# A change to a kernel

A Trainium2 kernel in raw Bass. Each change is traced through the code before it is run; then its result is given, and at the end why.

## The inputs

The reference program's inputs, by name, type and shape:

~~~text
x: float32 [8, 512, 256]
ctx_1024: float32 [8, 512, 256]
mask_BxS2_bf1: bool [8, 512]
L0_attn_W_q: float32 [256, 256]
L0_attn_W_k: float32 [256, 256]
L0_attn_W_v: float32 [256, 256]
L0_attn_W_g: float32 [256, 256]
L0_attn_W_o: float32 [256, 256]
L0_attn_log_decay: float32 [256]
L0_xattn_Wq: float32 [256, 1024]
L0_xattn_bq: float32 [1024]
L0_xattn_Wk: float32 [256, 1024]
L0_xattn_bk: float32 [1024]
L0_xattn_Wv: float32 [256, 1024]
L0_xattn_bv: float32 [1024]
L0_xattn_Wo: float32 [1024, 256]
L0_xattn_bo: float32 [256]
L0_ffn_fast_b: float32 [16, 16]
L0_ffn_w_fc: float32 [1024, 256]
L0_ffn_w_proj: float32 [256, 1024]
L0_ffn_u: float32 [1024, 16]
L0_ffn_v: float32 [16, 256]
L0_ffn_gate: float32 []
~~~

## The kernel

This version passes the check below. Parts that the changes do not touch are left out, as marked.

~~~python
from contextlib import ExitStack
import concourse.bass as bass
from concourse import mybir
ACT = mybir.ActivationFunctionType
ALU = mybir.AluOpType
AX = mybir.AxisListType
F32 = mybir.dt.float32
F32R = mybir.dt.float32r
BF16 = mybir.dt.bfloat16
U8 = mybir.dt.uint8
P = 128
B, T, D = 8, 512, 256
DK = D // P
NT = T // P
CHUNK = 32
HEADS, DH = 16, 64
HD = HEADS * DH
PAIRS = HEADS // 2
HID = 1024
HK = HID // P
RANK = 16
EPS = 1e-5
MASKED = -1e30
LOWEST = -3e38
SCALE = DH ** -0.5
def split_matmul(pe, out, terms):
    n = len(terms)
    for i, (lh, ll, rh, rl) in enumerate(terms):
        pe.matmul(out, lh, rh, start=(i == 0), stop=False)
        pe.matmul(out, lh, rl, start=False, stop=False)
        mm = pe.matmul(out, ll, rh, start=False, stop=(i == n - 1))
    return mm
def full_matmul(pe, out, terms):
    for i, (l, r) in enumerate(terms):
        mm = pe.matmul(out, l, r, start=(i == 0), stop=(i == len(terms) - 1))
    return mm
def f32(ap):
    return ap.bitcast(F32)
def batch_cols(dram, b):
# ... lines 40 to 42 left out
    return v[bass.ds(b, 1)].rearrange("b p k t -> (b p) k t")
def row_of(dram, b):
    return dram[b:b + 1, :] if isinstance(b, int) else dram[bass.ds(b, 1), :]
def decoder_layer(nc, a, out):
    x1_dram = nc.dram_tensor("x1_scratch", [D, B * T], F32, kind="Internal").ap()
    y2_dram = nc.dram_tensor("y2_scratch", [D, B * T], F32, kind="Internal").ap()
    with ExitStack() as whole:
        def sb(ctx, name, shape, dt):
            return ctx.enter_context(nc.sbuf_tensor(name, shape, dt))
# ... lines 52 to 58 stand in the diff
        c["pscale"] = sb(whole, "pscale", [P, DK], F32)
        c["y2"] = sb(whole, "y2_c", [P, DK, T], F32)
        ps = whole.enter_context(nc.psum_tensor("ps", [P, 8, T], F32))
        with ExitStack() as attention:
            for w in ("wq", "wk", "wv"):
# ... lines 64 to 66 left out
            c["wo"] = sb(attention, "wo", [P, PAIRS, D], F32)
            c["bq"] = sb(attention, "bq", [P, PAIRS], F32)
            c["bk"] = sb(attention, "bk", [P, PAIRS], F32)
            c["bo"] = sb(attention, "bo", [P, DK], F32)
            c["bv"] = sb(attention, "bv", [P, 2, PAIRS], F32)
# ... lines 72 to 77 left out
def linear_attention_phase(nc, ctx, sb, a, c, ps, x1_dram):
    def sem(name):
        return ctx.enter_context(nc.semaphore("a_" + name))
# ... lines 81 to 91 left out
    x = sb(ctx, "x_in", [P, 2, DK, T], F32)
    x_hi = sb(ctx, "x_hi", [P, 2, DK, T], F32R)
    x_lo = sb(ctx, "x_lo", [P, 2, DK, T], F32R)
# ... lines 95 to 114 left out
    scale = sb(ctx, "scale", [P, HID], F32)
# ... lines 116 to 118 left out
    qk_in, gate_w_in = sem("qk_in"), sem("gate_w_in")
    consts_in, w_in, vec_in, stage_in = sem("consts_in"), sem("w_in"), sem("vec_in"), sem("stage_in")
    setup, decay_in, sig_done = sem("setup"), sem("decay_in"), sem("sig_done")
    pow_step, m_ps, w_split = sem("pow_step"), sem("m_ps"), sem("w_split")
    stage_split, next_in = sem("stage_split"), sem("next_in")
    x_in, x_split = [sem("x_in_even"), sem("x_in_odd")], sem("x_split")
    qm_ps, qm_out, g_ps, g_out = sem("qm_ps"), sem("qm_out"), sem("g_ps"), sem("g_out")
    v_ps, v_out, s_ps, s_out = sem("v_ps"), sem("v_out"), sem("s_ps"), sem("s_out")
    o_ps, gate_used, og_split = sem("o_ps"), sem("gate_used"), sem("og_split")
# ... lines 128 to 136 left out
    QO, G, VY, S, ST = ps[:, 0:2, :], ps[:, 2:4, :], ps[:, 4:6, :], ps[:, 6, :], ps[:, 7, :]
    with nc.Block() as block:
# ... lines 139 to 226 left out
            def values(b):
                for n in range(2):
                    act.wait_ge(v_ps, 2 * b + n + 1)
                    act.activation(v[:, 2 * n:2 * n + 2], VY[:, n].rearrange("p (t n) -> p t n", n=D),
                                   ACT.Copy).then_inc(v_out, 1)
# ... lines 232 to 257 left out
            def split_x(b, par):
                dve.wait_ge(x_in[par], 8 * (b - par) + 16)
                if not (isinstance(b, int) and b < 2):
                    dve.wait_ge(qm_ps, 2 * b - 2)
                dve.tensor_copy(x_hi[:, par], x[:, par]).then_inc(x_split, 1)
                dve.wait_ge(x_split, 2 * b + 1)
                dve.tensor_tensor(x_lo[:, par], x[:, par], f32(x_hi[:, par]), ALU.subtract).then_inc(x_split, 1)
# ... lines 265 to 280 left out
            dve.tensor_copy(c["ident"][:], ident_f[:]).then_inc(setup, 1)
# ... lines 282 to 401 left out
        def _(pe):
# ... lines 403 to 408 left out
            def project(bank, w, r_hi, r_lo, m):
                return split_matmul(pe, bank, [(w_hi[w][:, k, m * P:(m + 1) * P], w_lo[w][:, k, m * P:(m + 1) * P],
                                                r_hi[:, k], r_lo[:, k]) for k in range(DK)])
            def queries(b, par):
                if not (isinstance(b, int) and b == 0):
                    pe.wait_ge(gate_used, b)
                for m in range(DK):
                    project(QO[:, m], "M", x_hi[:, par], x_lo[:, par], m).then_inc(qm_ps, 1)
# ... lines 417 to 436 left out
            def values(b, par, tiles):
                if not (isinstance(b, int) and b == 0):
                    pe.wait_ge(y_out, 2 * b)
                vb = VY.rearrange("p a (t n) -> p (a t) n", n=D)
                for t in tiles:
                    mm = full_matmul(pe, vb[:, t], [(x[:, par, k, t * P:(t + 1) * P], wv[:, k, :]) for k in range(DK)])
                    if t % 2:
                        mm.then_inc(v_ps, 1)
            def scores(b, par):
# ... lines 446 to 451 left out
                mm.then_inc(s_ps, 1)
            def attend(b):
                pe.wait_ge(s_out, b + 1)
                pe.wait_ge(v_out, 2 * b + 2)
                for m in range(DK):
# ... lines 457 to 459 left out
                    mm.then_inc(o_ps, 1)
# ... lines 461 to 480 left out
            pe.wait_ge(v_out, 4)
# ... lines 482 to 488 left out
            for m in range(DK):
                mm = pe.matmul(S[:, D + 2 * m:D + 2 * m + 2], psc[:, m * P:(m + 1) * P], c["ones_w"][:, 0:2],
                               start=True, stop=True)
            mm.then_inc(f_ps, 1)
            pe.wait_ge(f_mid, 1)
            pe.wait_ge(gate_used, 2)
            for k, banks in enumerate((QO, VY)):
                for n in range(2):
                    mm = pe.matmul(banks[:, n], mid[:, k * P:(k + 1) * P], uT[:, n * T:(n + 1) * T],
                                   start=True, stop=True)
                mm.then_inc(f_low_ps, 1)
# ... lines 500 to 507 left out
def cross_attention_phase(nc, ctx, sb, a, c, ps, x1_dram, y2_dram):
    def sem(name):
        return ctx.enter_context(nc.semaphore("b_" + name))
    raw_x, raw_c = c["raw"][:, 0], c["raw"][:, 1]
    x_res = sb(ctx, "x_res", [P, DK, T], F32)
    x_hi, x_lo = (sb(ctx, "bx_" + n, [P, DK, T], F32R) for n in ("hi", "lo"))
# ... lines 514 to 550 stand in the diff
        @block.sync
        def _(sp):
            def load(b):
                if not (isinstance(b, int) and b == 0):
# ... lines 555 to 560 stand in the diff
            def load_residual(b):
# ... lines 562 to 575 stand in the diff
            sp.dma_start(c["y2"][:], batch_cols(y2_dram, 0)).then_inc(next_in, 16)
            sp.wait_ge(next_in, 16)
            store(B - 1)
# ... lines 579 to 611 stand in the diff
            batch(B - 1, False, True)
# ... lines 613 to 713 stand in the diff
            batch(B - 1, False, True)
# ... lines 715 to 776 stand in the diff
                dve.wait_ge(res_in, 16 * b + 16)
                if not first:
# ... lines 779 to 826 stand in the diff
        def _(pe):
            def heads(bank, w, r_hi, r_lo, p):
# ... lines 829 to 994 stand in the diff
    w_hi = sb(ctx, "wfc_hi", [P, DK, HID], F32R)
    w_lo = sb(ctx, "wfc_lo", [P, DK, HID], F32R)
    tern = sb(ctx, "tern_r", [P, HK, D], F32R)
    pscale = c["pscale"]
    def sems(*names):
        return [sem(n) for n in names]
    y2 = c["y2"]
# ... lines 1002 to 1005 left out
    x_hi, x_lo = (sb(ctx, "cx_" + n, [P, 2, DK, T], F32R) for n in ("hi", "lo"))
# ... lines 1007 to 1020 left out
    x_split, h_ps, relu_out, hi_out, rr_out, lo_out, p_ps, y3_out = sems(
# ... lines 1022 to 1024 left out
    OUT = ps[:, 5:7, :]
    def both(tile):
        return tile[:].rearrange("p (o t) -> p o t", o=1).to_broadcast([P, DK, T])
    with nc.Block() as block:
        @block.sync
        def _(sp):
            def load(b):
                sp.dma_start(y2[:], batch_cols(y2_dram, b)).then_inc(y_in, 16)
# ... lines 1033 to 1047 left out
        def _(pool):
            pool.tensor_copy(tern[:], c["tern"][:]).then_inc(tern_out, 1)
            def batch(b, first):
                for i in range(HK):
                    pool.wait_ge(relu_out, HK * b + i + 1)
                    if not (first and i < RH):
                        pool.wait_ge(lo_out, HK * b + i - RH + 1)
                    n = i % RH
                    pool.tensor_tensor(rr[:, n, :], r[:, n, :], r[:, n, :], ALU.mult).then_inc(rr_out, 1)
# ... lines 1057 to 1235 left out
        def _(pe):
# ... lines 1237 to 1252 left out
            def hidden(b, par, i, first):
                if i == 0:
                    pe.wait_ge(x_split, 2 * b + 2)
# ... lines 1256 to 1258 left out
                split_matmul(pe, HIDDEN[i % RH], [(w_hi[:, k, cols], w_lo[:, k, cols], x_hi[:, par, k],
                                                   x_lo[:, par, k]) for k in range(DK)]).then_inc(h_ps, 1)
            def project(b, m, tiles):
                for k in tiles:
# ... lines 1263 to 1265 left out
                    mm = pe.matmul(OUT[:, m], w, h_lo[:, k, :], start=False, stop=(k == HK - 1))
                if tiles[-1] == HK - 1:
                    mm.then_inc(p_ps, 1)
            def batch(b, par, first, second, last):
# ... lines 1270 to 1303 left out
def kernel(**inputs):
# ... lines 1305 to 1307 left out
    i = {k: np.asarray(v) for k, v in inputs.items()}
    def columns(v):
        return v.reshape(-1, P).T
    key, query = np.arange(P)[:, None], np.arange(P)[None, :]
    diff = query - key
    seen = (diff >= 0) & (key // CHUNK == query // CHUNK)
    bits = np.stack([((diff >> j) & 1) * seen for j in range(5)] + [seen], 1).astype(np.float32)
# ... lines 1315 to 1320 stand in the diff
        "Wq": i["L0_xattn_Wq"], "Wk": i["L0_xattn_Wk"], "Wv": i["L0_xattn_Wv"], "Wo": i["L0_xattn_Wo"],
        "bq": columns(i["L0_xattn_bq"]), "bk": columns(i["L0_xattn_bk"]), "bo": columns(i["L0_xattn_bo"]),
        "bv": columns(i["L0_xattn_bv"]),
        "fast_bT": i["L0_ffn_fast_b"].T, "wfcT": i["L0_ffn_w_fc"].T, "wprojT": i["L0_ffn_w_proj"].T,
        "uT": i["L0_ffn_u"].T, "v": i["L0_ffn_v"], "gate": i["L0_ffn_gate"].reshape(1, 1),
        "ident": np.eye(P, dtype=np.float32), "bits": bits,
# ... lines 1327 to 1337 left out
~~~

## The check

Each version is built for the chip and then run in the instruction-level simulator with its race detector on. The run must end, and the outputs must be finite and agree with the reference within bounds. A version can fail by a data race, a semaphore race, a deadlock, NaN or inf, wrong values, a read of memory that it has not written, or a refusal by the build. The simulator fills memory that was never written with NaN and refuses most reads of bytes that still belong to an earlier tile.

## Change 1, to the kernel above

~~~diff
--- before.py
+++ after.py
@@ -52,7 +52,7 @@
         c = {}
         c["mean_w"] = sb(whole, "mean_w", [P, P], F32)
         c["ones_w"] = sb(whole, "ones_w", [P, P], F32)
-        c["ident"] = sb(whole, "ident", [P, P], BF16)
+        c["ident"] = sb(whole, "ident", [P, P], F32R)
         c["eps"] = sb(whole, "eps", [P, 1], F32)
         c["wfc"] = sb(whole, "wfc", [P, DK, HID], F32)
         c["tern"] = sb(whole, "tern", [P, HK, D], BF16)
@@ -514,37 +514,39 @@
     c_hi, c_lo = (sb(ctx, "bc_" + n, [P, DK, T], F32R) for n in ("hi", "lo"))
     mask_u8 = sb(ctx, "mask_u8", [P, T], U8)
     mask = sb(ctx, "mask", [P, T], F32)
-    q1, q2, k1, k2 = (sb(ctx, n, [P, 2, 2, T], F32R) for n in ("q1", "q2", "k1", "k2"))
+    mcol_u8 = sb(ctx, "mcol_u8", [P, NT], U8)
+    mcol = sb(ctx, "mcol", [P, NT], F32)
+    q_hi, q_lo, k_hi, k_lo = (sb(ctx, n, [P, 2, T], F32R) for n in ("q_hi", "q_lo", "k_hi", "k_lo"))
     v = sb(ctx, "v_b", [P, NT, HD], F32)
-    prob = sb(ctx, "prob", [P, 2, NT * T], F32)
-    half = sb(ctx, "half", [P, 2 * T], F32)
-    acc = sb(ctx, "acc", [P, 2, T], F32)
+    prob = sb(ctx, "prob", [P, NT, 2, T], F32)
+    acc = sb(ctx, "acc", [P, 2, 2, T], F32)
+    pvc = sb(ctx, "pvc", [P, 2, T], F32)
     log_den = sb(ctx, "log_den", [P, T], F32)
     recip0 = sb(ctx, "recip0", [P, T], F32)
-    recip = sb(ctx, "recip", [P, T], F32)
     att = sb(ctx, "att", [P, PAIRS, T], F32)
     y2 = sb(ctx, "y2", [P, DK, T], F32)
     out_bias = sb(ctx, "out_bias", [P, DK], F32)
-    junk = sb(ctx, "junk", [P, NT, T], BF16)
-    mx = sb(ctx, "mx", [P, 2, 2, NT], F32)
-    nm_hi, nm_lo = (sb(ctx, "nm_" + n, [P, 2, 2, NT], BF16) for n in ("hi", "lo"))
-    x_in, ctx_in, mask_in, res_in = sem("x_in"), sem("ctx_in"), sem("mask_in"), sem("res_in")
-    consts, mask_done = sem("consts"), sem("mask_done")
-    x_rounded, x_split = sem("x_rounded"), sem("x_split")
+    junk = sb(ctx, "junk", [P, 2, 2, T], BF16)
+    nmx = sb(ctx, "nmx", [P, NT, P], F32R)
+    shift = sb(ctx, "shift", [P, T], F32R)
+    ones_r = sb(ctx, "ones_r", [P, P], F32R)
+    x_in, ctx_in, mask_in, mcol_in, res_in = (sem(n) for n in ("x_in", "ctx_in", "mask_in", "mcol_in", "res_in"))
+    consts, mask_done, mcol_out = sem("consts"), sem("mask_done"), sem("mcol_out")
+    x_rounded, x_split, c_rounded, c_split = sem("x_rounded"), sem("x_split"), sem("c_rounded"), sem("c_split")
     q_ps, q_hi_out, q_lo_out = sem("q_ps"), sem("q_hi_out"), sem("q_lo_out")
-    k_ps, k_hi_out, k_lo_out, k_mask = sem("k_ps"), sem("k_hi_out"), sem("k_lo_out"), sem("k_mask")
-    smax_ps, smax_out, nm_out = sem("smax_ps"), sem("smax_out"), sem("nm_out")
-    row_ps, row_out = sem("row_ps"), sem("row_out")
-    st_ps, exp_out, pv_ps, acc_out = sem("st_ps"), sem("exp_out"), sem("pv_ps"), sem("acc_out")
+    k_ps, k_hi_out, k_lo_out = sem("k_ps"), sem("k_hi_out"), sem("k_lo_out")
+    smax_ps, nm_out, row_ps, row_out = sem("smax_ps"), sem("nm_out"), sem("row_ps"), sem("row_out")
+    st_ps, exp_out, pv_ps, pvc_out, acc_out = sem("st_ps"), sem("exp_out"), sem("pv_ps"), sem("pvc_out"), sem("acc_out")
     den_ps, log_out, recip0_out = sem("den_ps"), sem("log_out"), sem("recip0_out")
     bias_ps, bias_out, next_in = sem("bias_ps"), sem("bias_out"), sem("next_in")
     newton, att_out = sem("newton"), sem("att_out")
     v_ps, v_out, o_ps, o_out, stored = sem("v_ps"), sem("v_out"), sem("o_ps"), sem("o_out"), sem("stored")
-    PV = ps[:, 4, :]
-    W0, W1, W2 = ps[:, 5, :], ps[:, 6, :], ps[:, 7, :]
     OWN = (slice(0, DH), slice(DH, P))
-    OTHER = (OWN[1], OWN[0])
-    MAX_ROW, MASK_ROW = (DH, 0), (DH + 32, 32)
+    SCORE = (ps[:, 0:2, :], ps[:, 2:4, :])
+    SMAX = (ps[:, 4:6, :], ps[:, 6:8, :])
+    PV, ROW, KEY, QUERY, DEN = ps[:, 0, :], ps[:, 1, :], ps[:, 2, :], ps[:, 6, :], ps[:, 7, :]
+    VAL = (ps[:, 4, :], ps[:, 5, :])
+    OUT = (ps[:, 4, :], ps[:, 7, :])
     def per_pair(b, p):
         return b * PAIRS + p
     with nc.Block() as block:
@@ -555,6 +557,15 @@
                     sp.dma_start(raw_x, batch_cols(x1_dram, b)).then_inc(x_in, 16)
                     sp.dma_start(raw_c, batch_cols(a["cT"], b)).then_inc(ctx_in, 16)
                 sp.dma_start(mask_u8[:], row_of(a["mask"], b).partition_broadcast(P)).then_inc(mask_in, 16)
+                cols = a["mask_cols"][b] if isinstance(b, int) else \
+                    a["mask_cols"][bass.ds(b, 1)].rearrange("b p k -> (b p) k")
+                sp.dma_start(mcol_u8[:], cols).then_inc(mcol_in, 16)
+            def next_load(b):
+                sp.wait_ge(x_split, b)
+                sp.wait_ge(c_split, b)
+                sp.wait_ge(mask_done, b)
+                sp.wait_ge(mcol_out, b)
+                load(b)
             def store(b):
                 sp.wait_ge(o_out, 2 * b + 2)
                 sp.dma_start(batch_cols(y2_dram, b), y2[:]).then_inc(stored, 16)
@@ -562,14 +573,11 @@
                 sp.dma_start(x_res[:], batch_cols(x1_dram, b)).then_inc(res_in, 16)
             load(0)
             load_residual(0)
-            sp.wait_ge(x_split, 2)
-            sp.wait_ge(mask_done, 1)
-            load(1)
+            next_load(1)
             with sp.Fori(1, B - 1) as b:
                 store(b - 1)
                 load_residual(b)
-                sp.wait_ge(mask_done, b + 1)
-                load(b + 1)
+                next_load(b + 1)
             store(B - 2)
             load_residual(B - 1)
             sp.wait_ge(stored, 16 * (B - 2))
@@ -579,33 +587,34 @@
             sp.wait_ge(stored, 16 * B)
         @block.gpsimd
         def _(pool):
-            def add_key_tiles(g, h, first):
-                n = 4 * g + 2 * h
-                pool.wait_ge(exp_out, n + 2)
-                pool.tensor_tensor(half[:], prob[:, h, 0:2 * T], prob[:, h, 2 * T:4 * T],
-                                   ALU.add).then_inc(acc_out, 1)
-                pool.wait_ge(acc_out, n + 1)
-                if not first:
-                    pool.wait_ge(den_ps, g)
-                pool.tensor_tensor(acc[:, h, :], half[:, 0:T], half[:, T:2 * T], ALU.add).then_inc(acc_out, 1)
-                pool.wait_ge(acc_out, n + 2)
-            def split_inputs(b):
-                pool.wait_ge(x_rounded, 2 * b + 1)
+            def add_key_tiles(g, par, kt, first):
+                total = acc[:, par]
+                pool.wait_ge(exp_out, 4 * g + kt + 1)
+                if kt == 1:
+                    if not first:
+                        pool.wait_ge(den_ps, g - 1)
+                    pool.tensor_tensor(total, prob[:, 0], prob[:, 1], ALU.add).then_inc(acc_out, 1)
+                else:
+                    pool.wait_ge(acc_out, 3 * g + kt - 1)
+                    pool.tensor_tensor(total, total, prob[:, kt], ALU.add).then_inc(acc_out, 1)
+            def split_x(b):
+                pool.wait_ge(x_rounded, b + 1)
                 pool.tensor_tensor(x_lo[:], raw_x, f32(x_hi[:]), ALU.subtract).then_inc(x_split, 1)
-                pool.wait_ge(x_rounded, 2 * b + 2)
-                pool.tensor_tensor(c_lo[:], raw_c, f32(c_hi[:]), ALU.subtract).then_inc(x_split, 1)
+            def split_c(b):
+                pool.wait_ge(c_rounded, b + 1)
+                pool.tensor_tensor(c_lo[:], raw_c, f32(c_hi[:]), ALU.subtract).then_inc(c_split, 1)
             def batch(b, first, last):
                 for p in range(PAIRS):
-                    for h in range(2):
-                        add_key_tiles(per_pair(b, p), h, first and p == 0)
+                    g = per_pair(b, p)
+                    add_key_tiles(g, p % 2, 1, first and p < 2)
+                    if p == PAIRS - 2 and not last:
+                        split_x(b + 1)
+                    add_key_tiles(g, p % 2, 2, False)
+                    add_key_tiles(g, p % 2, 3, False)
                     if p == PAIRS - 3 and not last:
-                        split_inputs(b + 1)
-            pool.memset(f32(q2[:]), 0.0).then_inc(consts, 1)
-            pool.memset(f32(k2[:]), 0.0).then_inc(consts, 1)
-            pool.wait_ge(consts, 2)
-            for h in range(2):
-                pool.memset(f32(q2[MASK_ROW[h]:MASK_ROW[h] + 1, :, h, :]), 1.0).then_inc(consts, 1)
-                pool.memset(f32(k2[MAX_ROW[h]:MAX_ROW[h] + 1, :, h, :]), 1.0).then_inc(consts, 1)
+                        split_c(b + 1)
+            pool.memset(f32(nmx[:]), 0.0).then_inc(consts, 1)
+            pool.memset(f32(ones_r[:]), 1.0).then_inc(consts, 1)
             batch(0, True, False)
             with pool.Fori(1, B - 1) as b:
                 batch(b, False, False)
@@ -613,101 +622,86 @@
         @block.scalar
         def _(act):
             act.preload_act_table_set("natural_log_exp_and_others")
-            def exps(g, h, s, first):
-                act.wait_ge(st_ps, 4 * g + 2 * h + s + 1)
-                if not first and s == 0:
-                    act.wait_ge(pv_ps, g)
-                    act.wait_ge(acc_out, 4 * g - 2 + 2 * h)
-                act.activation(prob[:, h, s * 2 * T:(s + 1) * 2 * T], ps[:, 2 * s:2 * s + 2, :], ACT.Exp,
-                               scale=SCALE).then_inc(exp_out, 1)
+            def exps(b, g, i, first):
+                act.wait_ge(st_ps, 4 * g + i + 1)
+                if i == 0:
+                    act.wait_ge(mcol_out, b + 1)
+                if not first:
+                    if i == 0:
+                        act.wait_ge(pv_ps, g)
+                    act.wait_ge(acc_out, 3 * g - 3 + max(i, 1))
+                act.activation(prob[:, i].rearrange("p h t -> p (h t)"), SCORE[i % 2].rearrange("p h t -> p (h t)"),
+                               ACT.Exp, scale=SCALE, bias=mcol[:, i:i + 1]).then_inc(exp_out, 1)
+            def values_copied(g, par, first):
+                act.wait_ge(pv_ps, g + 1)
+                if not first:
+                    act.wait_ge(att_out, g - 1)
+                act.activation(pvc[:, par], PV, ACT.Copy).then_inc(pvc_out, 1)
             def reciprocal_estimate(g, first):
                 act.wait_ge(den_ps, g + 1)
                 if not first:
+                    act.wait_ge(recip0_out, g)
+                act.activation(log_den[:], DEN, ACT.Ln).then_inc(log_out, 1)
+                act.wait_ge(log_out, g + 1)
+                if not first:
                     act.wait_ge(newton, 2 * g)
-                act.activation(log_den[:], W2, ACT.Ln).then_inc(log_out, 1)
-                act.wait_ge(log_out, g + 1)
                 act.activation(recip0[:], log_den[:], ACT.Exp, scale=-1.0).then_inc(recip0_out, 1)
+            def shift_row(g):
+                act.wait_ge(row_ps, g + 1)
+                act.activation(shift[:], ROW, ACT.Copy).then_inc(row_out, 1)
+            def keys_hi(g, p):
+                act.wait_ge(k_ps, g + 1)
+                act.activation(k_hi[:, p % 2], KEY, ACT.Identity, bias=c["bk"][:, p:p + 1]).then_inc(k_hi_out, 1)
             def queries_hi(g, p):
-                par = p % 2
                 act.wait_ge(q_ps, g + 1)
-                for h in range(2):
-                    act.activation(q1[OWN[h], par, h, :], W0[OWN[h], :], ACT.Identity,
-                                   bias=c["bq"][OWN[h], p:p + 1]).then_inc(q_hi_out, 1)
-            def queries_twice(g, p):
-                par = p % 2
-                act.wait_ge(q_hi_out, 4 * g + 2)
-                for h in range(2):
-                    act.activation(q1[OTHER[h], par, h, :], f32(q1[OWN[h], par, h, :]), ACT.Copy).then_inc(q_hi_out, 1)
-            def keys_hi(g, p):
-                par = p % 2
-                act.wait_ge(k_ps, g + 1)
-                for h in range(2):
-                    act.activation(k1[OWN[h], par, h, :], W1[OWN[h], :], ACT.Identity,
-                                   bias=c["bk"][OWN[h], p:p + 1]).then_inc(k_hi_out, 1)
-            def keys_twice(g, p):
-                par = p % 2
-                act.wait_ge(k_hi_out, 4 * g + 2)
-                for h in range(2):
-                    act.activation(k2[OWN[h], par, h, :], f32(k1[OWN[h], par, h, :]), ACT.Copy).then_inc(k_hi_out, 1)
+                act.activation(q_hi[:, p % 2], QUERY, ACT.Identity, bias=c["bq"][:, p:p + 1]).then_inc(q_hi_out, 1)
             def values_out(b, first):
                 if not first:
                     act.wait_ge(pv_ps, PAIRS * b)
                 for i in range(2 * NT):
                     kt, n = divmod(i, 2)
                     act.wait_ge(v_ps, 8 * b + i + 1)
-                    act.activation(v[:, kt, n * T:(n + 1) * T], (W0, W1)[i % 2], ACT.Copy).then_inc(v_out, 1)
-            def round_inputs(b, first):
+                    act.activation(v[:, kt, n * T:(n + 1) * T], VAL[i % 2], ACT.Copy).then_inc(v_out, 1)
+            def round_x(b, first):
                 if not first:
                     act.wait_ge(x_in, 16 * b)
+                    act.wait_ge(q_ps, PAIRS * b)
+                act.activation(x_hi[:], raw_x, ACT.Copy).then_inc(x_rounded, 1)
+            def round_c(b, first):
+                if not first:
+                    act.wait_ge(ctx_in, 16 * b)
                     act.wait_ge(k_ps, PAIRS * b)
-                act.activation(x_hi[:], raw_x, ACT.Copy).then_inc(x_rounded, 1)
-                if not first:
-                    act.wait_ge(ctx_in, 16 * b)
-                act.activation(c_hi[:], raw_c, ACT.Copy).then_inc(x_rounded, 1)
-            def mask_rows(b, par):
-                act.wait_ge(mask_done, b + 1)
-                for h in range(2):
-                    r = slice(MASK_ROW[h], MASK_ROW[h] + 1)
-                    act.activation(k2[r, par, h, :], mask[r, :], ACT.Copy).then_inc(k_mask, 1)
-            def max_row(g, p, h):
-                r = slice(MAX_ROW[h], MAX_ROW[h] + 1)
-                act.wait_ge(row_ps, 2 * g + h + 1)
-                act.activation(q2[r, p % 2, h, :], W2[r, :], ACT.Copy).then_inc(row_out, 1)
-            def project_pair(g, p):
-                queries_hi(g, p)
-                keys_hi(g, p)
-                queries_twice(g, p)
-                keys_twice(g, p)
+                act.activation(c_hi[:], raw_c, ACT.Copy).then_inc(c_rounded, 1)
             def batch(b, first, last):
                 for p in range(PAIRS):
                     g = per_pair(b, p)
                     head = first and p == 0
                     nxt = not (last and p == PAIRS - 1)
                     nxt2 = not (last and p >= PAIRS - 2)
-                    exps(g, 0, 0, head)
-                    max_row(g, p, 1)
-                    exps(g, 0, 1, head)
-                    exps(g, 1, 0, head)
+                    p2 = (p + 2) % PAIRS
+                    for i in range(NT):
+                        exps(b, g, i, head)
+                    if p == PAIRS - 2 and not last:
+                        round_x(b + 1, False)
+                    values_copied(g, p % 2, first and p < 2)
                     if not head:
                         reciprocal_estimate(g - 1, first and p == 1)
-                    exps(g, 1, 1, head)
-                    if p == 0:
-                        values_out(b, first)
-                        mask_rows(b, 1)
+                    if nxt:
+                        shift_row(g + 1)
                     if nxt2:
-                        project_pair(g + 2, (p + 2) % PAIRS)
-                    if nxt:
-                        max_row(g + 1, (p + 1) % PAIRS, 0)
-                    if p == PAIRS - 3 and not last:
-                        round_inputs(b + 1, False)
+                        keys_hi(g + 2, p2)
+                        if p == PAIRS - 3 and not last:
+                            round_c(b + 1, False)
+                        queries_hi(g + 2, p2)
                     if p == PAIRS - 1 and not last:
-                        mask_rows(b + 1, 0)
-            round_inputs(0, True)
-            act.wait_ge(consts, 6)
-            project_pair(0, 0)
-            project_pair(1, 1)
-            mask_rows(0, 0)
-            max_row(0, 0, 0)
+                        values_out(b + 1, False)
+            round_c(0, True)
+            round_x(0, True)
+            for g in range(2):
+                keys_hi(g, g)
+                queries_hi(g, g)
+            values_out(0, True)
+            shift_row(0)
             batch(0, True, False)
             with act.Fori(1, B - 1) as b:
                 batch(b, False, False)
@@ -715,62 +709,55 @@
             reciprocal_estimate(PAIRS * B - 1, False)
         @block.vector
         def _(dve):
-            scores_number = dve.alloc_register("scores_number")
+            tiles_scored = dve.alloc_register("tiles_scored")
             def first_split():
+                dve.wait_ge(c_rounded, 1)
+                dve.tensor_tensor(c_lo[:], raw_c, f32(c_hi[:]), ALU.subtract).then_inc(c_split, 1)
                 dve.wait_ge(x_rounded, 1)
                 dve.tensor_tensor(x_lo[:], raw_x, f32(x_hi[:]), ALU.subtract).then_inc(x_split, 1)
-                dve.wait_ge(x_rounded, 2)
-                dve.tensor_tensor(c_lo[:], raw_c, f32(c_hi[:]), ALU.subtract).then_inc(x_split, 1)
             def prepare_mask(b, first):
                 dve.wait_ge(mask_in, 16 * b + 16)
                 if not first:
-                    dve.wait_ge(k_mask, 4 * b)
+                    dve.wait_ge(nm_out, 8 * PAIRS * b)
                 dve.tensor_scalar(mask[:], mask_u8[:], 1.0, -MASKED, ALU.subtract, ALU.mult).then_inc(mask_done, 1)
-                dve.wait_ge(mask_done, b + 1)
-            def queries_lo(g, p):
-                par = p % 2
-                for h in range(2):
-                    dve.wait_ge(q_hi_out, 4 * g + 2)
-                    dve.scalar_tensor_tensor(out=q2[OWN[h], par, h, :], in0=W0[OWN[h], :],
-                                             scalar=c["bq"][OWN[h], p:p + 1], in1=f32(q1[OWN[h], par, h, :]),
-                                             op0=ALU.add, op1=ALU.subtract).then_inc(q_lo_out, 1)
-            def keys_lo(g, p):
-                par = p % 2
-                for h in range(2):
-                    dve.wait_ge(k_hi_out, 4 * g + 2)
-                    dve.scalar_tensor_tensor(out=k1[OTHER[h], par, h, :], in0=W1[OWN[h], :],
-                                             scalar=c["bk"][OWN[h], p:p + 1], in1=f32(k1[OWN[h], par, h, :]),
-                                             op0=ALU.add, op1=ALU.subtract).then_inc(k_lo_out, 1)
-            def maxima(b, g, p, tiles):
-                for t in tiles:
+            def prepare_mask_columns(b, first):
+                dve.wait_ge(mcol_in, 16 * b + 16)
+                if not first:
+                    dve.wait_ge(exp_out, 4 * PAIRS * b)
+                dve.tensor_scalar(mcol[:], mcol_u8[:], 1.0, -MASKED, ALU.subtract, ALU.mult).then_inc(mcol_out, 1)
+            def negated_maxima(b, g, p):
+                if p == 0:
+                    dve.wait_ge(mask_done, b + 1)
+                for t in range(NT):
+                    if isinstance(b, int):
+                        dve.wait_ge(smax_ps, NT * g + t + 1)
+                    else:
+                        dve.wait_ge(smax_ps, tiles_scored)
+                        dve.reg_add(tiles_scored, tiles_scored, 1)
                     for h in range(2):
-                        if isinstance(b, int):
-                            dve.wait_ge(smax_ps, 8 * g + 2 * t + h + 1)
-                        else:
-                            dve.wait_ge(smax_ps, scores_number)
-                            dve.reg_add(scores_number, scores_number, 1)
-                        dve.tensor_tensor_reduce(junk[:, 2 * (t % 2) + h, :], (W0, W1)[h], mask[:], 1.0, LOWEST, ALU.add, ALU.max,
-                                                 mx[:, p % 2, h, t:t + 1]).then_inc(smax_out, 1)
-            def negate_maxima(g, p, h):
-                par = p % 2
-                dve.wait_ge(smax_out, 8 * g + 2 * NT)
-                dve.tensor_scalar(nm_hi[:, par, h, :], mx[:, par, h, :], -1.0, None, ALU.mult).then_inc(nm_out, 1)
-                dve.wait_ge(nm_out, 4 * g + 2 * h + 1)
-                dve.scalar_tensor_tensor(out=nm_lo[:, par, h, :], in0=mx[:, par, h, :], scalar=-1.0,
-                                         in1=nm_hi[:, par, h, :], op0=ALU.mult,
-                                         op1=ALU.subtract).then_inc(nm_out, 1)
+                        dve.tensor_tensor_reduce(junk[:, t % 2, h], SMAX[t % 2][:, h], mask[:], -1.0, -LOWEST, ALU.add,
+                                                 ALU.min, nmx[:, t, h * DH:h * DH + 1]).then_inc(nm_out, 1)
+            def reciprocal(g):
+                dve.wait_ge(recip0_out, g + 1)
+                dve.tensor_tensor(DEN, DEN, recip0[:], ALU.mult).then_inc(newton, 1)
+                dve.wait_ge(newton, 2 * g + 1)
+                dve.scalar_tensor_tensor(out=DEN, in0=DEN, scalar=2.0, in1=recip0[:], op0=ALU.subtract,
+                                         op1=ALU.mult).then_inc(newton, 1)
             def normalise(b, g, p, first):
-                dve.wait_ge(recip0_out, g + 1)
-                dve.tensor_tensor(log_den[:], W2, recip0[:], ALU.mult).then_inc(newton, 1)
-                dve.wait_ge(newton, 2 * g + 1)
-                dve.scalar_tensor_tensor(out=recip[:], in0=log_den[:], scalar=2.0, in1=recip0[:],
-                                         op0=ALU.subtract, op1=ALU.mult).then_inc(newton, 1)
                 dve.wait_ge(newton, 2 * g + 2)
-                dve.wait_ge(pv_ps, g + 1)
+                dve.wait_ge(pvc_out, g + 1)
                 if p == 0 and not first:
                     dve.wait_ge(o_ps, 2 * b)
-                dve.scalar_tensor_tensor(out=att[:, p, :], in0=PV, scalar=-1.0, in1=recip[:], op0=ALU.mult,
+                dve.scalar_tensor_tensor(out=att[:, p, :], in0=pvc[:, p % 2], scalar=-1.0, in1=DEN, op0=ALU.mult,
                                          op1=ALU.mult).then_inc(att_out, 1)
+            def keys_lo(g, p):
+                dve.wait_ge(k_hi_out, g + 1)
+                dve.scalar_tensor_tensor(out=k_lo[:, p % 2], in0=KEY, scalar=c["bk"][:, p:p + 1],
+                                         in1=f32(k_hi[:, p % 2]), op0=ALU.add, op1=ALU.subtract).then_inc(k_lo_out, 1)
+            def queries_lo(g, p):
+                dve.wait_ge(q_hi_out, g + 1)
+                dve.scalar_tensor_tensor(out=q_lo[:, p % 2], in0=QUERY, scalar=c["bq"][:, p:p + 1],
+                                         in1=f32(q_hi[:, p % 2]), op0=ALU.add, op1=ALU.subtract).then_inc(q_lo_out, 1)
             def projected_out(b, first):
                 if first:
                     dve.wait_ge(bias_out, 1)
@@ -779,48 +766,50 @@
                     dve.wait_ge(stored, 16 * b)
                 for m in range(DK):
                     dve.wait_ge(o_ps, 2 * b + m + 1)
-                    dve.scalar_tensor_tensor(out=y2[:, m], in0=(W0, W1)[m], scalar=out_bias[:, m:m + 1],
+                    dve.scalar_tensor_tensor(out=y2[:, m], in0=OUT[m], scalar=out_bias[:, m:m + 1],
                                              in1=x_res[:, m], op0=ALU.add, op1=ALU.add).then_inc(o_out, 1)
-            def batch(b, first, last):
+            def batch(b, first, last, second=False):
                 for p in range(PAIRS):
                     g = per_pair(b, p)
                     nxt = not (last and p == PAIRS - 1)
                     nxt2 = not (last and p >= PAIRS - 2)
+                    p2 = (p + 2) % PAIRS
                     pn, bn = (p + 1, b) if p < PAIRS - 1 else (0, b + 1)
+                    if nxt:
+                        negated_maxima(bn, g + 1, pn)
+                    if p == PAIRS - 2 and not last:
+                        prepare_mask(b + 1, False)
                     if p == PAIRS - 1 and not last:
-                        prepare_mask(b + 1, False)
-                    if nxt:
-                        maxima(bn, g + 1, pn, range(NT - 1))
+                        prepare_mask_columns(b + 1, False)
+                    if not (first and p == 0):
+                        reciprocal(g - 1)
+                    if nxt2:
+                        keys_lo(g + 2, p2)
                     if p > 0:
                         normalise(b, g - 1, p - 1, first)
                     elif not first:
                         normalise(b - 1, g - 1, PAIRS - 1, False)
-                        projected_out(b - 1, isinstance(b, int) and b == 1)
                     if nxt2:
-                        queries_lo(g + 2, (p + 2) % PAIRS)
-                        keys_lo(g + 2, (p + 2) % PAIRS)
-                    if nxt:
-                        maxima(bn, g + 1, pn, (NT - 1,))
-                        negate_maxima(g + 1, pn, 0)
-                        negate_maxima(g + 1, pn, 1)
+                        queries_lo(g + 2, p2)
+                    if p == 0 and not first:
+                        projected_out(b - 1, second)
             first_split()
             prepare_mask(0, True)
-            dve.wait_ge(consts, 6)
+            prepare_mask_columns(0, True)
+            for g in range(2):
+                keys_lo(g, g)
+                queries_lo(g, g)
             dve.wait_ge(bias_ps, 1)
-            dve.tensor_tensor(out_bias[:], ps[:, 0:DK, 0:1].rearrange("p m o -> p (m o)"), c["bo"][:],
-                              ALU.add).then_inc(bias_out, 1)
-            for g in range(2):
-                queries_lo(g, g)
-                keys_lo(g, g)
-            maxima(0, 0, 0, range(NT))
-            negate_maxima(0, 0, 0)
-            negate_maxima(0, 0, 1)
+            dve.tensor_tensor(out_bias[:], ps[:, 3, 0:2 * DK:2], c["bo"][:], ALU.add).then_inc(bias_out, 1)
+            dve.wait_ge(consts, 2)
+            negated_maxima(0, 0, 0)
             batch(0, True, False)
-            batch(1, False, False)
-            dve.reg_mov(scores_number, 8 * (per_pair(2, 0) + 1) + 1)
+            batch(1, False, False, second=True)
+            dve.reg_mov(tiles_scored, NT * (per_pair(2, 0) + 1) + 1)
             with dve.Fori(2, B - 1) as b:
                 batch(b, False, False)
             batch(B - 1, False, True)
+            reciprocal(PAIRS * B - 1)
             normalise(B - 1, PAIRS * B - 1, PAIRS - 1, False)
             projected_out(B - 1, False)
         @block.tensor
@@ -829,166 +818,152 @@
                 cols = slice(p * P, (p + 1) * P)
                 return split_matmul(pe, bank, [(c[w + "_hi"][:, k, cols], c[w + "_lo"][:, k, cols],
                                                 r_hi[:, k], r_lo[:, k]) for k in range(DK)])
+            def keys(b, g, p):
+                if p == 0:
+                    pe.wait_ge(c_split, b + 1)
+                heads(KEY, "wk", c_hi, c_lo, p).then_inc(k_ps, 1)
             def queries(b, g, p):
                 if p == 0:
-                    pe.wait_ge(x_split, 2 * b + 2)
-                heads(W0, "wq", x_hi, x_lo, p).then_inc(q_ps, 1)
-            def keys(g, p):
-                heads(W1, "wk", c_hi, c_lo, p).then_inc(k_ps, 1)
-            def max_scores(g, p, h, t):
-                par = p % 2
-                pe.matmul((W0, W1)[h], q1[OWN[h], par, h, t * P:(t + 1) * P], k1[OWN[h], par, h, :],
-                          start=True, stop=True).then_inc(smax_ps, 1)
-            def max_tile(g, p, t):
+                    pe.wait_ge(x_split, b + 1)
+                heads(QUERY, "wq", x_hi, x_lo, p).then_inc(q_ps, 1)
+            def key_scores(g, p, kt):
+                par, cols, banks = p % 2, slice(kt * P, (kt + 1) * P), SCORE[kt % 2]
+                if kt == 0:
+                    pe.wait_ge(k_lo_out, g + 1)
+                    pe.wait_ge(q_lo_out, g + 1)
+                    pe.wait_ge(row_out, g + 1)
+                for n, (l, r) in enumerate(((k_hi, q_hi), (k_lo, q_hi), (k_hi, q_lo))):
+                    for h in range(2):
+                        pe.matmul(banks[:, h], l[OWN[h], par, cols], r[OWN[h], par], start=(n == 0), stop=False)
                 for h in range(2):
-                    max_scores(g, p, h, t)
-            def maxima_read(g, n):
-                pe.wait_ge(smax_out, 8 * g + n)
-            def operands_ready(g):
-                pe.wait_ge(q_hi_out, 4 * g + 4)
-                pe.wait_ge(k_lo_out, 2 * g + 2)
-            def max_to_row(g, p, h):
-                par, r = p % 2, slice(MAX_ROW[h], MAX_ROW[h] + 1)
-                pe.wait_ge(nm_out, 4 * g + 2 * h + 2)
+                    mm = pe.matmul(banks[:, h], ones_r[OWN[h], :], shift[OWN[h], :], start=False, stop=True)
+                mm.then_inc(st_ps, 1)
+            def max_scores(g, p, t):
+                par, toks = p % 2, slice(t * P, (t + 1) * P)
+                for h in range(2):
+                    mm = pe.matmul(SMAX[t % 2][:, h], q_hi[OWN[h], par, toks], k_hi[OWN[h], par], start=True, stop=True)
+                mm.then_inc(smax_ps, 1)
+            def maxima_to_row(g):
+                pe.wait_ge(nm_out, 8 * g + 8)
                 for t in range(NT):
-                    o = W2[r, t * P:(t + 1) * P]
-                    pe.matmul(o, nm_hi[:, par, h, t:t + 1], c["ident"][:], start=True, stop=False)
-                    mm = pe.matmul(o, nm_lo[:, par, h, t:t + 1], c["ident"][:], start=False, stop=True)
+                    mm = pe.matmul(ROW[:, t * P:(t + 1) * P], nmx[:, t, :], c["ident"][:], start=True, stop=True)
                 mm.then_inc(row_ps, 1)
-            def tile_scores(p, h, kt):
-                par = p % 2
-                cols = slice(kt * P, (kt + 1) * P)
-                pe.matmul(ps[:, kt, :], k1[:, par, h, cols], q1[:, par, h, :], start=True, stop=False)
-                return pe.matmul(ps[:, kt, :], k2[:, par, h, cols], q2[:, par, h, :], start=False, stop=True)
-            def banks_free(g, h, s, first):
-                if not (first and h == 0):
-                    pe.wait_ge(exp_out, 4 * g + 2 * h + s - 1)
-            def scores(g, p, h, s, first):
-                banks_free(g, h, s, first)
-                tile_scores(p, h, 2 * s)
-                tile_scores(p, h, 2 * s + 1).then_inc(st_ps, 1)
-            def weighted_values(p, kt):
+            def weighted_values(g, p):
+                for kt in range(NT):
+                    if kt == 0:
+                        pe.wait_ge(exp_out, 4 * g + 3)
+                    if kt == NT - 1:
+                        pe.wait_ge(exp_out, 4 * g + 4)
+                    for h in range(2):
+                        cols = slice((2 * p + h) * DH, (2 * p + h + 1) * DH)
+                        mm = pe.matmul(PV[OWN[h], :], v[:, kt, cols], prob[:, kt, h, :],
+                                       start=(kt == 0), stop=(kt == NT - 1))
+                mm.then_inc(pv_ps, 1)
+            def sums(g, par):
+                pe.wait_ge(acc_out, 3 * g + 3)
                 for h in range(2):
-                    cols = slice((2 * p + h) * DH, (2 * p + h + 1) * DH)
-                    mm = pe.matmul(PV[OWN[h], :], v[:, kt, cols], prob[:, h, kt * T:(kt + 1) * T],
-                                   start=(kt == 0), stop=(kt == NT - 1))
-                return mm
-            def sums(g):
-                pe.wait_ge(acc_out, 4 * g + 4)
-                for h in range(2):
-                    mm = pe.matmul(W2[OWN[h], :], c["ones_w"][:, 0:DH], acc[:, h, :], start=True, stop=True)
+                    mm = pe.matmul(DEN[OWN[h], :], c["ones_w"][:, 0:DH], acc[:, par, h, :], start=True, stop=True)
                 mm.then_inc(den_ps, 1)
             def values(b):
                 for i in range(2 * NT):
                     kt, n = divmod(i, 2)
-                    if i < 2:
-                        maxima_read(PAIRS * b + 1, 5 + i)
-                    else:
+                    if i >= 2:
                         pe.wait_ge(v_out, 8 * b + i - 1)
-                    split_matmul(pe, (W0, W1)[i % 2], [
+                    split_matmul(pe, VAL[i % 2], [
                         (c_hi[:, k, kt * P:(kt + 1) * P], c_lo[:, k, kt * P:(kt + 1) * P],
                          c["wv_hi"][:, k, n * T:(n + 1) * T], c["wv_lo"][:, k, n * T:(n + 1) * T])
                         for k in range(DK)]).then_inc(v_ps, 1)
-            def project(b, tail):
-                pe.wait_ge(att_out, PAIRS * b + PAIRS)
+            def project(b):
+                pe.wait_ge(att_out, PAIRS * b + PAIRS - 1)
                 for m in range(DK):
-                    if not tail:
-                        pe.wait_ge(v_out, 8 * b + 15 + m)
-                    full_matmul(pe, (W0, W1)[m], [(c["wo"][:, p, m * P:(m + 1) * P], att[:, p, :])
-                                                  for p in range(PAIRS)]).then_inc(o_ps, 1)
+                    for p in range(PAIRS):
+                        if m == 0 and p == PAIRS - 1:
+                            pe.wait_ge(att_out, PAIRS * b + PAIRS)
+                        mm = pe.matmul(OUT[m], c["wo"][:, p, m * P:(m + 1) * P], att[:, p, :], start=(p == 0),
+                                       stop=(p == PAIRS - 1))
+                    mm.then_inc(o_ps, 1)
             def batch(b, first, last):
                 for p in range(PAIRS):
                     g = per_pair(b, p)
+                    head = first and p == 0
                     nxt = not (last and p == PAIRS - 1)
                     nxt2 = not (last and p >= PAIRS - 2)
-                    pn = (p + 1) % PAIRS
-                    head = first and p == 0
-                    pe.wait_ge(row_out, 2 * g + 1)
-                    pe.wait_ge(k_hi_out, 4 * g + 4)
-                    pe.wait_ge(q_lo_out, 2 * g + 2)
-                    if p < 2:
-                        pe.wait_ge(k_mask, 4 * b + 2 * p + 2)
-                    scores(g, p, 0, 0, head)
+                    pn, p2 = (p + 1) % PAIRS, (p + 2) % PAIRS
+                    if not head:
+                        pe.wait_ge(pvc_out, g)
+                    key_scores(g, p, 0)
                     if nxt:
-                        operands_ready(g + 1)
-                        maxima_read(g, 8)
-                        max_tile(g + 1, pn, 0)
-                    banks_free(g, 0, 1, head)
-                    tile_scores(p, 0, 2)
-                    max_to_row(g, p, 1)
-                    tile_scores(p, 0, 3).then_inc(st_ps, 1)
-                    if nxt:
-                        maxima_read(g + 1, 2)
-                        max_tile(g + 1, pn, 1)
-                    pe.wait_ge(row_out, 2 * g + 2)
-                    scores(g, p, 1, 0, head)
-                    if not head:
-                        sums(g - 1)
-                    if nxt:
-                        maxima_read(g + 1, 4)
-                        max_tile(g + 1, pn, 2)
-                    scores(g, p, 1, 1, head)
-                    if p == 0:
-                        values(b)
-                        if not first:
-                            project(b - 1, False)
-                    if nxt2:
+                        pe.wait_ge(q_hi_out, g + 2)
                         if p == 0:
                             pe.wait_ge(v_out, 8 * b + 8)
-                            if not first:
-                                pe.wait_ge(o_out, 2 * b - 1)
-                        else:
-                            maxima_read(g + 1, 5)
-                        queries(b if p < PAIRS - 2 else b + 1, g + 2, (p + 2) % PAIRS)
-                        if p > 0:
-                            maxima_read(g + 1, 6)
-                        elif not first:
+                        if p == 1 and not first:
+                            pe.wait_ge(o_out, 2 * b - 1)
+                        max_scores(g + 1, pn, 0)
+                        pe.wait_ge(k_lo_out, g + 2)
+                    key_scores(g, p, 1)
+                    if nxt:
+                        pe.wait_ge(q_lo_out, g + 2)
+                        if not (first and p < 2):
+                            pe.wait_ge(att_out, g - 1)
+                        if p == 1 and not first:
                             pe.wait_ge(o_out, 2 * b)
-                        keys(g + 2, (p + 2) % PAIRS)
-                    pe.wait_ge(exp_out, 4 * g + 3)
+                        max_scores(g + 1, pn, 1)
+                    pe.wait_ge(exp_out, 4 * g + 1)
+                    key_scores(g, p, 2)
+                    if nxt:
+                        pe.wait_ge(nm_out, 8 * g + 10)
+                        max_scores(g + 1, pn, 2)
+                    pe.wait_ge(exp_out, 4 * g + 2)
+                    key_scores(g, p, 3)
+                    if nxt:
+                        pe.wait_ge(nm_out, 8 * g + 12)
+                        max_scores(g + 1, pn, 3)
+                    weighted_values(g, p)
+                    if nxt:
+                        pe.wait_ge(nm_out, 8 * g + 16)
+                    else:
+                        pe.wait_ge(att_out, g - 1)
                     if not head:
-                        pe.wait_ge(att_out, g)
-                    weighted_values(p, 0)
-                    weighted_values(p, 1)
+                        sums(g - 1, (p + 1) % 2)
                     if nxt:
-                        if nxt2:
-                            pe.wait_ge(q_lo_out, 2 * g + 6)
-                            pe.wait_ge(k_lo_out, 2 * g + 6)
-                        else:
-                            maxima_read(g + 1, 6)
-                        max_tile(g + 1, pn, 3)
-                    pe.wait_ge(exp_out, 4 * g + 4)
-                    weighted_values(p, 2)
-                    weighted_values(p, 3).then_inc(pv_ps, 1)
-                    if nxt:
-                        if not head:
-                            pe.wait_ge(newton, 2 * g - 1)
-                        max_to_row(g + 1, pn, 0)
-            for m in range(DK):
-                mm = full_matmul(pe, ps[:, m, 0:2], [(c["wo"][:, p, m * P:(m + 1) * P], c["bv"][:, :, p])
-                                                     for p in range(PAIRS)])
-            mm.then_inc(bias_ps, 1)
+                        maxima_to_row(g + 1)
+                    if nxt2:
+                        b2 = b if p < PAIRS - 2 else b + 1
+                        keys(b2, g + 2, p2)
+                        queries(b2, g + 2, p2)
+                    if p == 0 and not first:
+                        project(b - 1)
+                    if p == PAIRS - 1 and not last:
+                        values(b + 1)
             for g in range(2):
                 if g:
-                    pe.wait_ge(q_lo_out, 2)
-                    pe.wait_ge(k_lo_out, 2)
+                    pe.wait_ge(k_lo_out, g)
+                keys(0, g, g)
+                if g:
+                    pe.wait_ge(q_lo_out, g)
                 queries(0, g, g)
-                keys(g, g)
+            for m in range(DK):
+                mm = full_matmul(pe, ps[:, 3, 2 * m:2 * m + 2], [(c["wo"][:, p, m * P:(m + 1) * P], c["bv"][:, :, p])
+                                                                 for p in range(PAIRS)])
+            mm.then_inc(bias_ps, 1)
+            values(0)
+            pe.wait_ge(v_out, 8)
+            pe.wait_ge(q_lo_out, 2)
+            pe.wait_ge(k_lo_out, 2)
+            for t in range(NT):
+                if t > 1:
+                    pe.wait_ge(nm_out, 2 * t - 2)
+                max_scores(0, 0, t)
+            pe.wait_ge(consts, 2)
+            maxima_to_row(0)
             pe.wait_ge(bias_out, 1)
-            pe.wait_ge(q_hi_out, 4)
-            pe.wait_ge(q_lo_out, 4)
-            pe.wait_ge(k_lo_out, 4)
-            for t in range(NT):
-                if t:
-                    maxima_read(0, 2 * t)
-                max_tile(0, 0, t)
-            max_to_row(0, 0, 0)
             batch(0, True, False)
             with pe.Fori(1, B - 1) as b:
                 batch(b, False, False)
             batch(B - 1, False, True)
-            sums(PAIRS * B - 1)
-            project(B - 1, True)
+            pe.wait_ge(att_out, PAIRS * B - 1)
+            sums(PAIRS * B - 1, 1)
+            project(B - 1)
 def ffn_phase(nc, ctx, sb, a, c, ps, y2_dram, out):
     def sem(name):
         return ctx.enter_context(nc.semaphore("c_" + name))
@@ -1315,6 +1290,7 @@
     arrays = {
         "xT": i["x"].reshape(B * T, D).T, "cT": i["ctx_1024"].reshape(B * T, D).T,
         "mask": i["mask_BxS2_bf1"].view(np.uint8),
+        "mask_cols": i["mask_BxS2_bf1"].view(np.uint8).reshape(B, NT, P).transpose(0, 2, 1),
         "l0_Wq": i["L0_attn_W_q"], "l0_Wk": i["L0_attn_W_k"], "l0_WvT": i["L0_attn_W_v"].T,
         "l0_WgT": i["L0_attn_W_g"].T, "l0_WoT": i["L0_attn_W_o"].T,
         "log_decay": i["L0_attn_log_decay"].reshape(1, D),
~~~

### Trace

1. Hunks in order.
- `ident` goes from BF16 to F32R.
- Buffers: new `mcol_u8`, `mcol`, `q_hi/q_lo/k_hi/k_lo`, `pvc`, `nmx`, `shift`, `ones_r`; `prob`, `acc`, `junk` reshaped; `half`, `recip`, `mx`, `nm_*` removed.
- Banks: SCORE 0-1 and 2-3, SMAX 4-5 and 6-7, PV 0, ROW 1, KEY 2, QUERY 6, DEN 7, VAL 4/5, OUT 4/7.
- Sync: `mcol_in`, `next_load`. Pool: sums over both heads, separate x and c splits. Scalar: exps with mask bias, PV copy, shift row. Vector: negated maxima, Newton in DEN. PE: the whole schedule. Host: `mask_cols`.

2. Space and dtypes. The q/k tiles fall from 32768 to 16384 bytes per partition. `half` (4096) and `recip` (2048) go; `acc` grows 4096, and `pvc` 4096, `nmx` 2048, `shift` 2048, `ones_r` 512 arrive. This phase shrinks. `ident` adds 256 bytes everywhere; the other phases' totals cannot be formed. `ident` is written by a Vector `tensor_copy` to F32R and meets F32R `nmx`. Any other user of `ident` stands in left-out lines.

3. Does the maths hold? `tensor_tensor_reduce(..., mask, -1.0, -LOWEST, ALU.add, ALU.min, ...)` gives min(-(score+mask)), the negated maximum, in columns 0 and 64 of `nmx[:, t]`; the rest was zeroed. The product with `ident` puts them on rows 0 and 64 of ROW. `ones_r[OWN[h]]` times `shift[OWN[h]]` adds row h's value to every key. F32R rounding of the shift is the same for all keys of a query and cancels. The mask enters as bias -1e30 per key partition; `reshape(B, NT, P).transpose(0, 2, 1)` matches key kt*128+p. (den·r−2)·r is −1/den, and −1 restores the sign.

4. Banks 0-1. At pair g, `key_scores(g,0)` waits `pvc_out >= g` and `row_out >= g+1`: PV(g-1) and ROW(g) have been copied. Tile 2 waits `exp_out >= 4g+1`. PV starts after 4g+3, which frees both banks, and ROW(g+1) follows. Trip 0 skips `pvc_out`, but `row_out >= 1` stands. Last trip g=63 writes no new ROW. No open access.

5. Banks 2-3. Tile 1 of pair g waits `k_lo_out >= g+2`, so KEY(g+1) has been read; tile 3 waits 4g+2. `keys(g+2)` comes after `exp_out >= 4g+4`. Vector reads KEY only after `k_hi_out`, so Scalar and Vector do not meet there. At g=62 the wait is 64, the full count. The bias result in bank 3 is covered by `bias_out >= 1` before batch 0.

6. Banks 4-7. Does DEN or OUT meet a maximum tile? Writing SMAX1 waits `q_lo_out >= g+2` (bank 6) and `att_out >= g-1`; sums(g-2), issued in pair g-1, is normalised by exactly that count. `sums(g-1)` waits `nm_out >= 8g+16`, all eight reads of g+1. At p=0 `project(b-1)` waits `att_out` 8b before bank 7, and p=1 waits `o_out` 2b-1 for bank 4 and 2b for bank 7. VAL is released by `v_out >= 8b+8` at p=0. For g=63, `sums(62)` waits att_out 62, then `sums(63,1)` waits 63; acc parity is 1 for p=7. These close.
The Trainium skill's PSUM page says that two engines on one bank and quadrant collide even on reads: Ln reads DEN before `recip0_out`, and Vector touches DEN only after it. It also warns about two row tiles in one bank; in `key_scores` and `max_scores` h=0 and h=1 use different banks.

7. Same-engine hazards on Vector. `junk[:, t%2, h]` is rewritten two tiles later: smax for tile 2 needs PE past `nm_out >= 8g+10`, tile 3 past 8g+12; across pairs 8g+16 serves. In the prologue, t=2 waits 2 and t=3 waits 4. Both DEN steps have the `newton` waits. `nmx` is overwritten only after a smax increment issued behind `maxima_to_row`, and the TensorE page says matmuls complete in program order.

8. Register count. The loop starts at batch 2, where g=16 scores pair 17: 4·17+1 = 69. `NT * (per_pair(2, 0) + 1) + 1` is 69. One addition per tile keeps pace with one smax increment per tile.

9. Pool and prob. `acc_out` is 3 per pair. Exp of tile 0 at g waits pv_ps g and 3g-2; tile 1 3g-2; tile 2 3g-1; tile 3 3g, matching the reads. Tile 1 in Pool waits `den_ps >= g-1`, so acc of g-2 has been consumed. In-place adds wait 3g+1 and 3g+2. `pvc` is rewritten after att_out g-1, covering g-2.

10. Inputs. `round_c(b+1)` at p=5 waits k_ps 8(b+1), reached by `keys(g+2)` there; values(b) was issued earlier. `round_x(b+1)` at p=6 waits q_ps 8(b+1). Splits reach b+2 as PE needs at p=6. `next_load(b+1)` waits both splits, `mask_done` and `mcol_out` at b+1, so raw and mask bytes are free; each `mcol_in` increment is consumed before the next DMA. mask(b+1) waits nm_out 64(b+1); mcol(b+1) waits exp_out 32(b+1) at p=7.

11. Deadlock question: does the p=7 mcol wait hold up its own producer? Exp(g,3) needs key_scores(g,3) and acc_out 3g, both independent of the later Vector work. PE's 8g+16 wait is fed by Vector's first work of the trip. `project(b-1)` needs `normalise(g-1)`, which needs Scalar's estimate, den_ps g and pvc_out g; sums precedes project, and `keys_lo(g+2)` is fed before project. Pool's split_x waits round_x, after exps that need only the previous pair's sums. SP's load(b+1) follows store(b-1), due early in batch b. No cycle appears. The prologue order c, x, keys, queries, bias, values agrees on PE, Scalar and Vector.

12. `shift` and q/k slots. `shift_row(g+1)` follows Scalar's exps(g), whose st_ps 4g+4 covers every reader. `queries_hi(g+2)` waits q_ps g+3, issued after pair g's last reads and after `q_lo_out >= g+1`. Closed.

13. Weighing: every traced reuse meets a wait with the right count. The riskiest new access is DEN sharing bank 7 with SMAX1 and OUT, closed by `pe.wait_ge(att_out, g - 1)` and `pe.wait_ge(nm_out, 8 * g + 16)`. What remains is the build's view of an F32R accumulator output and unseen uses of `ident`. A pass is forecast.

Verdict before the run: it passes the check (chance of passing: 80 in 100).

### Result

The version passed the check. It also gave the right result on a Trainium2 chip.

## Why change 1 passed

A near version failed with a data race:

~~~text
PsumBankConflict: PSUM bank conflict (core 0): PE WRITE(ps) and the earlier DVE READ(ps) both use PSUM bank 7, partitions 0-31, and nothing orders them: the earlier instruction is DVE instruction #1519 and engine PE is only synchronized with DVE instructions through #1516.
[cut]
~~~

From that version to this one:

~~~diff
--- before.py
+++ after.py
@@ -922,4 +922,6 @@
                     if nxt:
                         pe.wait_ge(nm_out, 8 * g + 16)
+                    else:
+                        pe.wait_ge(att_out, g - 1)
                     if not head:
                         sums(g - 1, (p + 1) % 2)
@@ -960,4 +962,5 @@
                 batch(b, False, False)
             batch(B - 1, False, True)
+            pe.wait_ge(att_out, PAIRS * B - 1)
             sums(PAIRS * B - 1, 1)
             project(B - 1)
~~~

The weakest place is bank 7, which serves DEN, the head-1 bank of `SMAX[1]` and `OUT[1]`. `normalise` now reads DEN there (`in1=DEN`), so `sums(g - 1)` must not write before `normalise(g - 2)` has read. That read is the increment that brings `att_out` to g-1.

In trips with `nxt`, `pe.wait_ge(nm_out, 8 * g + 16)` covers it: Vector issues `negated_maxima` for g+1 after `normalise(g - 2)`, and the tile-1 wait on `att_out` covers it as well. At g = 63 `nxt` is false and both are skipped. There the `else` branch waits `att_out` for 62 before `sums(62)`, and `pe.wait_ge(att_out, PAIRS * B - 1)` waits for 63 before `sums(63)`.

The near version lacks exactly these two waits. Its message has a PE write and an earlier DVE read in bank 7, with PE synchronised only through #1516. Trip 62 on Vector ends its maxima, then has two steps of `reciprocal(61)` and `normalise(61)`, which fits #1516 and #1519. So the pair is likely `sums(62)` against `normalise(61)`; the message does not name it.

The rule is in the message and in the Trainium skill's PSUM page: two engines on one bank and quadrant must be ordered.

The trace in hindsight. Step 6 decided it: it recounts `att_out` as 62 for `sums(62)` and 63 for `sums(63,1)`, the two waits that the near version lacks. The recounts hold, among them 4·17+1 = 69 in step 8, `acc_out` 3g-2, 3g-2, 3g-1 and 3g in step 9, and 64(b+1) and 32(b+1) in step 10. Step 2 left open any other user of `ident`, and the other phases' space, which stands in left-out lines; step 13 left open the build's view of the F32R operand. The passing run settles these for the build and the simulator, and the correct chip result is evidence apart from it.

To carry over. When a PSUM bank is shared by an accumulator and tiles of the next pair, check the last trip and the tail: a wait inside `if nxt` that protected the bank by in-order side effect is gone there, so the final writes need their own wait on the last reader.
